# A change to a kernel

A Trainium2 kernel in raw Bass. Each change is traced through the code before it is run; then its result is given, and at the end why.

## The kernel

This version passes the check below. Parts that the changes do not touch are left out, as marked.

~~~python
from contextlib import ExitStack
import concourse.bass as bass
from concourse import mybir
ALU = mybir.AluOpType
ACT = mybir.ActivationFunctionType
AX = mybir.AxisListType
F32 = mybir.dt.float32
F32R = mybir.dt.float32r
F16 = mybir.dt.float16
BF16 = mybir.dt.bfloat16
I32 = mybir.dt.int32
U32 = mybir.dt.uint32
P = 128
# ... lines 14 to 17 left out
def block_kernel(nc, word_ids, type_ids, pos_ids, word_emb, pos_emb, type_emb, gamma, beta,
# ... lines 19 to 21 left out
    C = word_emb.shape[1]
    T = word_ids.shape[1]
    H = logit_scale.shape[0]
    D = C // H
    L = out.shape[0]
    NPOS = P // L
    E = b_g2.shape[0]
    HD = C // E
# ... lines 30 to 33 left out
    U = L // 2
    NQKV = 3 * C
    NW2 = 3 * C + G1
    DA = D + 1
    WIDE = 3
    ctx = ExitStack()
    with ctx:
        def sb(name, shape, dt=F32):
            return ctx.enter_context(nc.sbuf_tensor(name, shape, dt))
        def pb(name, shape, dt=F32):
            return ctx.enter_context(nc.psum_tensor(name, shape, dt))
        def sem(name):
            return ctx.enter_context(nc.semaphore(name))
        def two(name, shape, dt=F32):
            return [sb(f"{name}{i}", shape, dt) for i in range(2)]
# ... lines 49 to 51 left out
        pos_row_i = sb("pos_row_i", [P, T * P], I32)
# ... lines 53 to 61 left out
        ident = sb("ident", [P, P])
        ident_h = sb("ident_h", [P, P], F16)
        ident_b = sb("ident_b", [P, P], BF16)
# ... lines 65 to 80 left out
        wp_f = sb("wp_f", [P, 2, C])
# ... lines 82 to 85 left out
        causal = sb("causal", [P, 2, P], BF16)
        conv_c = sb("conv_c", [HD, 4])
# ... lines 88 to 113 left out
        qks = two("qks", [P, 2 * H, 4 * D], F16)
# ... lines 115 to 118 left out
        vaug = two("vaug", [P, H + WIDE - 1, DA])
# ... lines 120 to 124 left out
        psA = pb("psA", [P, 512])
        psB = pb("psB", [P, 512])
        psC = pb("psC", [P, 512])
        psD = pb("psD", [P, 512])
        psS = pb("psS", [P, 2, 512])
        psT = pb("psT", [P, 2, 512])
# ... lines 131 to 146 left out
        s_one = sem("ones_columns")
# ... lines 148 to 174 left out
        s_ul = sem("unit_lo")
# ... lines 176 to 194 left out
        p_st = two("p_st", [P, 2, 6])
        p_mv = two("p_mv", [P, 2, 2])
        p_ve = two("p_ve", [P, 2])
        p_rs = two("p_rs", [P, 2])
# ... lines 199 to 207 stand in the diff
        g_lb = sb("g_lb", [P, L * E])
        g_nm = sb("g_nm", [P, L])
        g_df = sb("g_df", [P, L * E])
        g_ex = sb("g_ex", [P, L * E])
        g_sm = sb("g_sm", [P, L])
        g_rs = sb("g_rs", [P, L])
        g_g = sb("g_g", [P, L * E])
        g_mn = sb("g_mn", [P, L, 2])
        g_kp = sb("g_kp", [P, L, E])
        g_ks = sb("g_ks", [P, L])
        g_eg = sb("g_eg", [P, L * E])
        g_ek = sb("g_ek", [P, L * E])
# ... lines 220 to 234 stand in the diff
        q_st = sem("p_stats")
        q_rs = sem("p_rstd")
        q_xn = sem("p_xn_done")
        q_xT = sem("p_x_transposed")
# ... lines 239 to 242 left out
        q_qe = sem("p_qk_copied")
        q_cv = sem("p_conv")
        q_rl = sem("p_relu")
        q_vc = sem("p_v_copied")
        q_gp = sem("p_gate_products")
# ... lines 248 to 254 stand in the diff
        q_pT = sem("p_p_transposed")
        q_pa = sem("p_pt_copied_act")
# ... lines 257 to 265 stand in the diff
        pX = [psA, psB]
        pQ = [psT, psS]
# ... lines 268 to 276 stand in the diff
                eng.wait_ge(s, value)
        def steps(eng, stages, n, last, enter=None):
            lo = last + 2
            hi = lo + (n - lo) // 2 * 2
            def one(s):
                stages(s, s % 2, lambda off: 0 <= s - off < n)
            for s in range(lo):
                one(s)
            if enter:
                enter()
            with eng.Fori(lo, hi - 1, 2) as s:
                for k in range(2):
# ... lines 289 to 294 stand in the diff
        pvo = pvw[:, 0:H, :]
        @block.sync
        def _(sp):
            sp.dma_start(ids_w[:], word_ids).then_inc(s_ids, 16)
            sp.dma_start(pos_row_i[:], pos_ids.partition_broadcast(P)).then_inc(s_tabs, 16)
# ... lines 300 to 304 left out
            sp.dma_start(wi_f[CB:CB + 1, 1, :], b_in.unsqueeze(0)).then_inc(s_win, 16)
# ... lines 306 to 308 left out
            sp.dma_start(wo_f[CB:CB + 1, 1, :], b_out.unsqueeze(0)).then_inc(s_wop, 16)
            hs16 = head_scale.rearrange("h a b -> h (a b)")
            sp.dma_start(hs_col[:, 0:1], hs16[0:P // D, :].unsqueeze(1).broadcast_to([P // D, D, 1])).then_inc(s_wop, 16)
            sp.dma_start(hs_col[0:CB, 1:2], hs16[P // D:H, :].unsqueeze(1).broadcast_to([H - P // D, D, 1])).then_inc(s_wop, 16)
            sp.dma_start(wp_f[:, 0, :], w_p[0:P, :]).then_inc(s_wop, 16)
            sp.dma_start(wp_f[0:CB, 1, :], w_p[P:C, :]).then_inc(s_wop, 16)
            sp.dma_start(wp_f[CB:CB + 1, 1, :], b_p.unsqueeze(0)).then_inc(s_wop, 16)
            for dst, src in ((slice(0, 2 * C), w_qk), (slice(3 * C, NW2), w_g1)):
                sp.dma_start(w2_f[:, 0, dst], src[0:P, :]).then_inc(s_w2, 16)
                sp.dma_start(w2_f[0:CB, 1, dst], src[P:C, :]).then_inc(s_w2, 16)
            for e in range(E):
                dst = slice(2 * C + e * HD, 2 * C + (e + 1) * HD)
                sp.dma_start(w2_f[:, 0, dst], w_v[e, 0:P, :]).then_inc(s_w2, 16)
                sp.dma_start(w2_f[0:CB, 1, dst], w_v[e, P:C, :]).then_inc(s_w2, 16)
            sp.dma_start(w2_f[CB:CB + 1, 1, 0:2 * C], b_qk.unsqueeze(0)).then_inc(s_w2, 16)
            sp.dma_start(w2_f[CB:CB + 1, 1, 2 * C:3 * C], b_v.rearrange("e d -> (e d)").unsqueeze(0)).then_inc(s_w2, 16)
            sp.dma_start(w2_f[CB:CB + 1, 1, 3 * C:NW2], b_g1.unsqueeze(0)).then_inc(s_w2, 16)
            sp.dma_start(conv_c[:, 0:3], conv_w.rearrange("c a k -> c (a k)")).then_inc(s_w2, 16)
            sp.dma_start(conv_c[:, 3:4], conv_b.unsqueeze(1)).then_inc(s_w2, 16)
            sp.dma_start(wg2_b[:].rearrange("p e g -> p (e g)"), w_g2.rearrange("e g -> (e g)").partition_broadcast(P)).then_inc(s_w2, 16)
            sp.dma_start(bg2_b[:], b_g2.partition_broadcast(P)).then_inc(s_w2, 16)
            def store_h1(t, b):
                wait(sp, s_h1, t + 1)
                sp.dma_start(h_scratch[bass.ts(t, P), :], h1t[b][:]).then_inc(s_st1[b], 16)
            def stages(s, b, on):
                if on(6):
                    store_h1(s - 6, b)
            src = h_scratch.rearrange("(n l) c -> n l c", l=L)
            def load_rows(t0, t1, signal):
                for b in range(2):
                    sp.wait_ge(s_st1[b], 16 * ((t1 + 1 - b) // 2))
                rows = slice(NPOS * t0, NPOS * t1)
                sp.dma_start(hb[rows, :, :], src[rows, :, :]).then_inc(signal, 16)
# ... lines 342 to 347 left out
            def store_out(u, b):
                wait(sp, q_o, u + 1)
                sp.dma_start(out[bass.ds(2 * u, 2), :, :].rearrange("a n c -> n a c"), p_o[b]).then_inc(s_out[b], 16)
# ... lines 351 to 354 left out
            for b in range(2):
                sp.wait_ge(s_out[b], 16 * (U // 2))
        @block.gpsimd
        def _(pool):
            pool.iota(iota_p[:], pattern=[[0, 1]], base=0, channel_multiplier=1,
                      allow_small_or_imprecise_dtypes=True).then_inc(s_pc, 1)
            pool.memset(ident[:], 0.0).then_inc(s_pc, 1)
# ... lines 362 to 365 left out
            def gather(t):
                pool.indirect_dma_start(
                    word[:, t, :], None, word_emb,
                    bass.IndirectOffsetOnAxis(ids_w[:, t:t + 1].bitcast(U32), 0)).then_inc(s_word[min(t, LO)], 16)
# ... lines 370 to 373 left out
            pool.affine_select(out=own_pos[:], in_=own_pos[:], compare_op=ALU.is_ge, fill=0.0, base=0,
                               pattern=[[-L, NPOS]], channel_multiplier=1).then_inc(s_pc, 1)
            pool.wait_ge(s_pc, 5)
            pool.affine_select(out=own_pos[:], in_=own_pos[:], compare_op=ALU.is_ge, fill=0.0, base=L - 1,
                               pattern=[[L, NPOS]], channel_multiplier=-1).then_inc(s_own, 1)
# ... lines 379 to 381 left out
            def mask_rows(p):
                pool.wait_ge(s_zero, 6)
                r0 = 64 * p + J
                pool.affine_select(out=mm_own[:, p, :], in_=mm_own[:, p, :], compare_op=ALU.is_ge, fill=0.0,
                                   base=L * r0, pattern=[[1, P]], channel_multiplier=-L).then_inc(s_mm, 1)
# ... lines 387 to 390 left out
                pool.affine_select(out=mm_own[:, p, :], in_=mm_own[:, p, :], compare_op=ALU.is_ge, fill=0.0,
                                   base=L - 1 - L * r0, pattern=[[-1, P]], channel_multiplier=L).then_inc(s_mm, 1)
# ... lines 393 to 395 left out
            def causal_mask():
                pool.affine_select(out=causal[:], in_=causal[:], compare_op=ALU.is_ge, fill=CAUSAL_OFF, base=0,
# ... lines 398 to 402 left out
            def rnorm(t, b):
# ... lines 404 to 409 left out
                pool.tensor_tensor(rnk[b][:], rno[b][:], qk_scale[:], ALU.mult).then_inc(s_rn, 1)
            def unit_lo(t, b):
                wait(pool, s_uh, 2 * t + 2)
                u = unit[b][:].rearrange("p (h d) -> p h d", d=D)
                pool.tensor_tensor(qks[b][:, 0:H, D:2 * D], u[:, 0:H, :], qks[b][:, 0:H, 0:D], ALU.subtract).then_inc(s_ul, 1)
                pool.tensor_tensor(qks[b][:, H:2 * H, 2 * D:3 * D], u[:, H:2 * H, :], qks[b][:, H:2 * H, 0:D], ALU.subtract).then_inc(s_ul, 1)
            pool.wait_ge(s_zero, 4)
            def stages(s, b, on):
                if on(1):
                    wait(pool, s_nd, 2 * s)
                    rstd(ve2[1 - b], rs2[1 - b], mv2[1 - b], eps[:, 0:1], s_ln2, s - 1)
                filling = isinstance(s, int) and s < LAST - 1
                if not filling and on(2):
                    rnorm(s - 2, b)
                if on(0):
                    wait(pool, s_e1, 4 * s + 4)
                    rstd(ve1[b], rs1[b], mv1[b], eps[:, 2:3], s_ln1, s)
                if filling and on(2):
                    rnorm(s - 2, b)
                if on(3):
                    unit_lo(s - 3, 1 - b)
                if isinstance(s, int) and s < LO:
                    if s == 0:
                        mask_rows(0)
                        causal_mask()
                    if s == 1:
# ... lines 436 to 441 stand in the diff
                wait(pool, q_lg, u - 1)
                pool.tensor_tensor(p_rw[b][:], p_rl[b][:].unsqueeze(2).broadcast_to([P, 2, E, G1]),
                                   wg2_b[:].unsqueeze(1).broadcast_to([P, 2, E, G1]), ALU.mult).then_inc(q_gp, 1)
            def rstd2(u, b):
                wait(pool, q_st, 4 * u + 4)
# ... lines 447 to 474 stand in the diff
            act.dma_start(ids_t[:], type_ids).then_inc(s_tabs, 16)
            act.dma_start(gamma_b[:], gamma.partition_broadcast(P)).then_inc(s_misc, 16)
            act.dma_start(beta_b[:], beta.partition_broadcast(P)).then_inc(s_misc, 16)
            act.dma_start(lscale[:], logit_scale.rearrange("h a b -> (h a b)").partition_broadcast(P)).then_inc(s_misc, 16)
            act.wait_ge(s_qsc, 1)
            act.activation(qk_scale[:, 0:H], lscale_min[:], ACT.Exp).then_inc(s_qsc, 1)
            act.wait_ge(s_win, 48)
            act.activation(wi_hi[:], wi_f[:], ACT.Copy).then_inc(s_wh, 1)
            def late_setup():
                act.wait_ge(s_w2, 16 * 17)
                act.activation(w2_hi[:], w2_f[:], ACT.Copy).then_inc(s_w2h, 1)
            def x_hi(t, b):
                wait(act, s_xT, t + 1)
                wait(act, s_qkv, t - 1)
                act.activation(xt_hi[b][:].rearrange("p a n -> p (a n)"), psA[:, 2 * P:4 * P], ACT.Copy).then_inc(s_hi, 1)
            def copy_qk(t, b):
                wait(act, s_qk, t + 1)
                wait(act, s_unit, t - 1)
                act.activation(qkf[b][:], psC[:, 0:2 * C], ACT.Copy).then_inc(s_qc, 1)
            def squares(t, b):
                wait(act, s_qkv, t + 1)
                wait(act, s_va, t - 1)
                act.activation(vnew[b][:], psD[:, 0:C], ACT.Copy).then_inc(s_v, 1)
# ... lines 498 to 500 left out
            def unit_hi(t, b, of_k):
# ... lines 502 to 506 left out
                if of_k:
                    to = qks[b][:, H:2 * H, 0:2 * D].rearrange("p h (a x) -> p h a x", x=D)
                else:
                    to = qks[b][:, 0:H, :].rearrange("p h (a x) -> p h a x", x=2 * D)[:, :, :, 0:D]
                act.activation(to, u[:, of_k * H:(of_k + 1) * H, :].unsqueeze(2).broadcast_to([P, H, 2, D]), ACT.Copy).then_inc(s_uh, 1)
            def copy_qkt(t, b, g):
                wait(act, s_tr, 3 * t + g + 1)
                wait(act, s_st, 3 * (t - 2) + g + 1)
                act.activation(qkt[b][:, g, :, :].rearrange("p a n -> p (a n)"), trb, ACT.Copy).then_inc(s_qkt, 1)
            def copy_max(t, b):
                wait(act, s_mT, t + 1)
                wait(act, s_st, 3 * (t - 1))
                act.activation(nmt[b][:], mtb, ACT.Copy).then_inc(s_nmt, 1)
            def exps(t, b, g):
                wait(act, s_st, 3 * t + g + 1)
                wait(act, s_pv, 3 * (t - 2) + g + 1)
                act.activation(et[b][:, 2 * g:2 * g + 2, :, :].rearrange("q j p c -> q p j c"),
                               psT[:, :, 0:2 * P].rearrange("q p (j c) -> q p j c", j=2),
                               ACT.Exp, scale=1.0 / KEY_SCALE).then_inc(s_ex, 1)
            def copy_ot(t, b):
                wait(act, s_oT, t + 1)
                wait(act, s_pr, t - 1)
                act.activation(ot[b][:].rearrange("p a n -> p (a n)"), psA[:, 2 * P:4 * P], ACT.Copy).then_inc(s_ot, 1)
            def stages(s, b, on):
                for g in range(NG):
                    if on(5):
                        exps(s - 5, 1 - b, g)
                    if g == 0 and on(2):
                        squares(s - 2, b)
                    if g == 2 and on(1):
                        x_hi(s - 1, 1 - b)
                    if on(4):
                        copy_qkt(s - 4, b, g)
                    if g > 0 and on(3):
                        unit_hi(s - 3, 1 - b, g - 1)
                if on(1):
                    copy_qk(s - 1, 1 - b)
                if on(4):
                    copy_max(s - 4, b)
                if on(5):
                    copy_ot(s - 5, 1 - b)
                if isinstance(s, int) and s == LAST:
                    late_setup()
            steps(act, stages, T, LAST)
            def p_hi(u, b):
                wait(act, q_xT, u + 1)
                wait(act, q_vg, u - 1)
# ... lines 554 to 575 stand in the diff
                if on(2):
                    p_qkcopy(s - 2, b)
                    p_vgcopy(s - 2, b)
            act.wait_ge(s_w2, 16 * 17)
            steps(act, stages2, U, 3)
            def gate_exp():
                act.wait_ge(q_gd, 3)
                act.activation(g_ex[:], g_df[:], ACT.Exp).then_inc(q_ga, 1)
# ... lines 584 to 618 stand in the diff
            dve.memset(w2_f[:, 1, :], 0.0).then_inc(s_zero, 1)
            dve.memset(wo_f[:, 1, :], 0.0)
            dve.memset(wp_f[:, 1, :], 0.0)
            dve.memset(hs_col[:], 1.0).then_inc(s_zero, 1)
# ... lines 623 to 627 left out
            dve.tensor_copy(ident_h[:], ident[:]).then_inc(s_id, 1)
            dve.tensor_copy(ident_b[:], ident[:]).then_inc(s_id, 1)
            for b in range(2):
                dve.memset(qks[b][:].rearrange("p h x -> p (h x)").bitcast(U32), 0)
                dve.memset(nmx[b][:].bitcast(U32), 0)
            dve.memset(mm_own[:], MASK_K).then_inc(s_zero, 1)
            dve.memset(mm_sel[:], 0.0).then_inc(s_zero, 1)
            dve.memset(causal[:], 0.0).then_inc(s_zero, 1)
            for b in range(2):
# ... lines 637 to 648 stand in the diff
                for b in range(2):
                    for h0_, f in ((0, MASK_Q), (H, MASK_K)):
                        dve.tensor_scalar(qks[b][:, h0_:h0_ + H, 3 * D:3 * D + NPOS],
                                          own_pos[:].unsqueeze(1).broadcast_to([P, H, NPOS]), f, None, ALU.mult).then_inc(s_qm, 1)
                    dve.memset(qks[b][:, 0:H, 3 * D + NPOS:3 * D + NPOS + 1], -MASK_Q).then_inc(s_qm, 1)
                    dve.memset(qks[b][:, H:2 * H, 3 * D + NPOS:3 * D + NPOS + 1], MASK_K).then_inc(s_qm, 1)
                    for p in range(2):
                        o = 64 * p + J
                        dve.tensor_scalar(nmx[b][:, o:o + NPOS], own_pos[:], MASK_Q, None, ALU.mult).then_inc(s_qm, 1)
# ... lines 658 to 671 left out
            def early_setup():
                dve.wait_ge(s_misc, 16 * 3)
                dve.tensor_scalar(lscale_min[:], lscale[:], LOG_SCALE_MAX, None, ALU.min).then_inc(s_qsc, 1)
                dve.memset(qk_scale[:, H:2 * H], KEY_SCALE).then_inc(s_qsc, 1)
                dve.wait_ge(s_wh, 1)
                dve.tensor_tensor(wi_lo[:], wi_f[:], wi_hi[:].bitcast(F32), ALU.subtract).then_inc(s_wl, 1)
            def mask_sums():
# ... lines 679 to 681 left out
                dve.tensor_tensor(mm_lhs[:], mm_sel[:], mm_sum[:].unsqueeze(1).broadcast_to([P, J, P]), ALU.add).then_inc(s_mm, 1)
            def late_setup():
                dve.wait_ge(s_wop, 16 * 8)
                for c in range(2):
                    dve.tensor_scalar(wo_s[:, c, :], wo_f[:, c, :], hs_col[:, c:c + 1], None, ALU.mult).then_inc(s_ws, 1)
# ... lines 687 to 689 left out
            def build_onehot(t, b):
                wait(dve, s_pos, t - 1)
                dve.tensor_scalar(onehot[b][:], pos_row_i[:, bass.ts(t, P)], iota_p[:, 0:1], None, ALU.is_equal).then_inc(s_oh, 1)
            def embed(t, b):
# ... lines 694 to 697 left out
                dve.scalar_tensor_tensor(emb_a[b][:], type_diff[:], type_f[:, bass.ds(t, 1)],
                                         word[:, bass.ds(t, 1), :].rearrange("p a c -> p (a c)"), ALU.mult, ALU.add).then_inc(s_e1, 1)
                if not isinstance(t, int) or t >= 1:
                    stats2_end(t - 1, 1 - b)
            def embed_rows(t, b):
                wait(dve, s_e1, 4 * t + 1)
                wait(dve, s_pos, t + 1)
                dve.tensor_tensor(emb_b[b][:], emb_a[b][:], psA[:, 0:C], ALU.add).then_inc(s_e1, 1)
# ... lines 706 to 711 left out
            def centre(t, b):
                wait(dve, s_e1, 4 * t + 4)
                dve.scalar_tensor_tensor(nrg[b][:], emb_b[b][:], mv1[b][:, 0:1], gamma_b[:], ALU.subtract, ALU.mult).then_inc(s_aff, 1)
            def normalise(t, b):
                wait(dve, s_ln1, 2 * t + 2)
                wait(dve, s_aff, 2 * t + 1)
                dve.scalar_tensor_tensor(h0[:, bass.ds(t, 1), :].rearrange("p a c -> p (a c)"), nrg[b][:], rs1[b][:, 0:1], beta_b[:],
                                         ALU.mult, ALU.add).then_inc(s_aff, 1)
# ... lines 720 to 722 left out
            def stats2(t, b):
                if isinstance(t, int):
                    stats2_waits(t)
                dve.bn_stats(st2[b][:], h0[:, bass.ds(t, 1), :].rearrange("p a c -> p (a c)")).then_inc(s_nd, 1)
# ... lines 727 to 755 left out
            def maxima(t, b, g):
# ... lines 757 to 759 left out
                dve.tensor_reduce(dst, psS[:, :, 0:2 * P].rearrange("q p (j c) -> q p j c", j=2), AX.X, ALU.max,
                                  negate=True).then_inc(s_mx, 1)
            def attn_out(t, b):
                wait(dve, s_pv, 3 * t + 3)
                dve.reciprocal(rsum[b][:].unsqueeze(2), pvo[:, :, D:DA]).then_inc(s_rc, 1)
                wait(dve, s_rc, t + 1)
                wait(dve, s_oT, t - 1)
                dve.tensor_tensor(oa[b][:, 0:C].rearrange("p (h d) -> p h d", d=D), pvo[:, :, 0:D],
                                  rsum[b][:].unsqueeze(2).broadcast_to([P, H, D]), ALU.mult).then_inc(s_oa, 1)
            def residual(t, b):
# ... lines 770 to 772 left out
                dve.tensor_tensor(h1t[b][:], psA[:, 0:C], h0[:, bass.ds(t, 1), :].rearrange("p a c -> p (a c)"), ALU.add).then_inc(s_h1, 1)
            dve.wait_ge(s_pc, 1)
            dve.wait_ge(s_misc, 16 * 3)
            def stages(s, b, on):
# ... lines 777 to 817 left out
                if isinstance(s, int):
# ... lines 819 to 823 left out
                    if s == T + 1:
                        w2_setup()
            steps(dve, stages, T, LAST, lambda: dve.wait_ge(s_word[LO], 16 * (T - LO)))
            def p_stats(u, b):
                for a in range(2):
                    dve.bn_stats(p_st[b][:, a, :], hb[:, bass.ds(2 * u + a, 1), :].rearrange("p a c -> p (a c)")).then_inc(q_st, 1)
# ... lines 830 to 834 left out
            def p_norm(u, b):
                wait(dve, q_rs, 2 * u + 2)
                wait(dve, q_xT, u - 1)
                for a in range(2):
                    dve.tensor_scalar(p_xn[b][:, a, 0:C], hb[:, bass.ds(2 * u + a, 1), :].rearrange("p a c -> p (a c)"), p_mv[b][:, a, 0:1],
                                      p_rs[b][:, a:a + 1], ALU.subtract, ALU.mult).then_inc(q_xn, 1)
            def p_lo(u, b):
                wait(dve, q_hi, u + 1)
                dve.tensor_tensor(p_xl[b][:].rearrange("p a n -> p (a n)"), pX[b][:],
# ... lines 844 to 851 stand in the diff
            def p_logits(u, b):
                wait(dve, q_gp, u + 1)
                dve.tensor_reduce(g_lg[:, bass.ds(2 * E * u, 2 * E)], p_rw[b][:].rearrange("p a e g -> p (a e) g"), AX.X, ALU.add).then_inc(q_lg, 1)
            def stages2(s, b, on):
# ... lines 856 to 871 left out
            steps(dve, stages2, U, 3)
            def three(x):
                return x.rearrange("p (a e) -> p a e", e=E)
            def bc(x):
                return x.unsqueeze(2).broadcast_to([P, L, E])
            def gate_softmax():
                dve.wait_ge(q_lg, U)
                dve.tensor_tensor(three(g_lb[:]), three(g_lg[:]), bg2_b[:].unsqueeze(1).broadcast_to([P, L, E]), ALU.add).then_inc(q_gd, 1)
                dve.wait_ge(q_gd, 1)
                dve.tensor_reduce(g_nm[:], three(g_lb[:]), AX.X, ALU.max, negate=True).then_inc(q_gd, 1)
                dve.wait_ge(q_gd, 2)
                dve.tensor_tensor(three(g_df[:]), three(g_lb[:]), bc(g_nm[:]), ALU.add).then_inc(q_gd, 1)
            def gate_probs():
                dve.wait_ge(q_ga, 1)
                dve.tensor_reduce(g_sm[:], three(g_ex[:]), AX.X, ALU.add).then_inc(q_gd, 1)
                dve.wait_ge(q_gd, 4)
                dve.reciprocal(g_rs[:], g_sm[:]).then_inc(q_gd, 1)
                dve.wait_ge(q_gd, 5)
                dve.tensor_tensor(three(g_g[:]), three(g_ex[:]), bc(g_rs[:]), ALU.mult).then_inc(q_gd, 1)
            def gate_keep():
                g3 = three(g_g[:])
                dve.wait_ge(q_gd, 6)
                dve.tensor_tensor(g_mn[:], g3[:, :, 1:3], g3[:, :, 0:2], ALU.min).then_inc(q_gd, 1)
                dve.wait_ge(q_gd, 7)
                dve.tensor_tensor(g_kp[:, :, 0:1], g3[:, :, 0:1], g_mn[:, :, 1:2], ALU.is_ge).then_inc(q_gd, 1)
                dve.tensor_tensor(g_kp[:, :, 2:3], g3[:, :, 2:3], g_mn[:, :, 0:1], ALU.is_gt).then_inc(q_gd, 1)
                dve.wait_ge(q_gd, 9)
                dve.tensor_tensor(g_ks[:].unsqueeze(2), g_kp[:, :, 0:1], g_kp[:, :, 2:3], ALU.add).then_inc(q_gd, 1)
                dve.wait_ge(q_gd, 10)
                dve.tensor_scalar(g_kp[:, :, 1:2], g_ks[:].unsqueeze(2), -1.0, 2.0, ALU.mult, ALU.add).then_inc(q_gd, 1)
            def gate_weights():
                dve.wait_ge(q_gd, 11)
                dve.wait_ge(q_ga, 2)
                dve.tensor_tensor(three(g_ek[:]), three(g_eg[:]), g_kp[:], ALU.mult).then_inc(q_gd, 1)
                dve.wait_ge(q_gd, 12)
                dve.tensor_reduce(g_es[:], three(g_ek[:]), AX.X, ALU.add).then_inc(q_gd, 1)
                dve.wait_ge(q_gd, 13)
# ... lines 909 to 934 stand in the diff
                    wait(dve, s_out[b], (u - b) * 8)
                dve.tensor_tensor(p_o[b], pR.rearrange("p (a n) -> p a n", a=2), hb[:, bass.ds(2 * u, 2), :], ALU.add).then_inc(q_o, 1)
# ... lines 937 to 947 stand in the diff
                if on(0):
# ... lines 949 to 960 stand in the diff
            def keep_warm(bank, n, width=P):
                for _ in range(n):
                    pe.matmul(bank[:, 0:width], ident_h[:], keep_in[:, 0:width], start=True, stop=True)
            pe.wait_ge(s_pc, 3)
            pe.wait_ge(s_id, 3)
            keep_warm(psT[:, 0, :], 60)
            pe.wait_ge(s_pp, 4)
            def pos_rows(t, b):
                wait(pe, s_oh, t + 1)
                wait(pe, s_h1, t - 5)
                for k in range(3):
                    m = pe.matmul(psA[:, 0:C], onehot[b][:], pos_parts[:, k, :], start=(k == 0), stop=(k == 2))
                m.then_inc(s_pos, 1)
            def x_transpose(t, b):
                wait(pe, s_xn, t + 1)
                wait(pe, s_e1, 4 * (t + 1) + 2 if not isinstance(t, int) else 4 * min(t + 1, T - 1) + 2)
                wait(pe, s_h1, t - 4)
                for c in range(2):
                    m = pe.transpose(psA[:, (c + 2) * P:(c + 3) * P], xn[b][:, c * P:(c + 1) * P], ident[:])
# ... lines 980 to 983 left out
            def qk_product(t, b):
                wait(pe, s_lo, t + 1)
                wait(pe, s_qc, t)
                if isinstance(t, int) and t == 0:
                    pe.wait_ge(s_wl, 1)
                    pe.wait_ge(s_one, 2)
                for x, w, first, last in qkv_parts(b):
                    m = pe.matmul(psC[:, 0:2 * C], x, w[:, 0:2 * C], start=first, stop=last)
                m.then_inc(s_qk, 1)
            def v_product(t, b):
                wait(pe, s_v, t)
                wait(pe, s_oa, t - 3)
                for x, w, first, last in qkv_parts(b):
                    m = pe.matmul(psD[:, 0:C], x, w[:, 2 * C:3 * C], start=first, stop=last)
                m.then_inc(s_qkv, 1)
            def transposes(t, b, g):
                wait(pe, s_ul, 2 * t + 2)
# ... lines 1001 to 1003 left out
                for i in range(4):
                    h0_ = (i // 2) * H + 4 * g + 2 * (i % 2)
# ... lines 1006 to 1031 left out
            def weighted(t, b, g):
                wait(pe, s_ex, 3 * t + g + 1)
                if g == 0:
                    wait(pe, s_v, t + 4 if not isinstance(t, int) else min(t + 4, T))
# ... lines 1036 to 1041 left out
            def out_transpose(t, b):
                wait(pe, s_oa, t + 1)
                wait(pe, s_lo, t + 5 if not isinstance(t, int) else min(t + 5, T))
# ... lines 1045 to 1055 left out
            def stages(s, b, on):
# ... lines 1057 to 1076 left out
                if isinstance(s, int) and 0 < s < 5:
                    keep_warm(psT[:, 0, :], 14)
# ... lines 1079 to 1082 left out
                if isinstance(s, int) and 0 < s < 5:
                    keep_warm(psT[:, 0, :], 14)
                if on(1):
                    qk_product(s - 1, 1 - b)
                elif isinstance(s, int) and s > T:
                    wait(pe, s_qc, T)
                    keep_warm(psC, 12)
# ... lines 1090 to 1095 left out
                if isinstance(s, int) and s in WARM_END:
                    wait(pe, s_qc, s)
                    keep_warm(psC, WARM_END[s])
                if isinstance(s, int) and s > T:
                    keep_warm(psC, 6)
                if on(5):
                    out_transpose(s - 5, 1 - b)
            steps(pe, stages, T, LAST)
            keep_warm(psC, 30, 4 * P)
            def p_xT(u, b):
                wait(pe, q_xn, 2 * u + 2)
                if isinstance(u, int) and u == 0:
                    pe.wait_ge(s_h1, T)
                    pe.wait_ge(s_w2l, 1)
                    pe.wait_ge(s_cz, 1)
                wait(pe, q_lo, u - 1)
                for c in range(2):
                    for a in range(2):
                        o = 256 * c + P * a
                        m = pe.transpose(pX[b][:, o:o + P], p_xn[b][:, a, c * P:(c + 1) * P], ident[:])
# ... lines 1116 to 1122 stand in the diff
                for i in range(3):
                    o = pQ[b][:, i // 2, 256 * (i % 2):256 * (i % 2) + 256]
                    for k in range(n):
                        x, w = parts[k // 2]
                        m = pe.matmul(o, w[:, k % 2, i * P:(i + 1) * P], x[:, k % 2, :], start=(k == 0), stop=(k == n - 1))
# ... lines 1128 to 1134 left out
            def stages2(s, b, on):
                if on(1):
                    p_xT(s - 1, 1 - b)
                if isinstance(s, int) and s == 1:
                    keep_warm(psC, 9, 4 * P)
# ... lines 1140 to 1215 stand in the diff
def kernel(**inputs):
    import numpy as _np
    import concourse.bacc as _bacc
    from concourse import mybir as _mybir
# ... lines 1220 to 1225 left out
    laid = {
        'word_ids': by_tile(a['x']).reshape(-1, 128).T,
        'type_ids': by_tile(a['mask_BS_i1_0']).reshape(-1, 128).T,
# ... lines 1229 to 1231 left out
        'w_in': a['L0_attn_in_proj_weight'].T, 'b_in': a['L0_attn_in_proj_bias'],
        'logit_scale': a['L0_attn_logit_scale'], 'head_scale': a['L0_attn_head_scale'],
        'w_out': a['L0_attn_out_w'].T, 'b_out': a['L0_attn_out_b'],
# ... lines 1235 to 1239 left out
    laid['w_g2'] = a['L0_ffn_Wg2'].T
# ... lines 1241 to 1255 left out
~~~

## The check

Each version is built for the chip and then run in the instruction-level simulator with its race detector on. The run must end, and the outputs must be finite and agree with the reference within bounds. A version can fail by a data race, a semaphore race, a deadlock, NaN or inf, wrong values, a read of memory that it has not written, or a refusal by the build. The simulator fills memory that was never written with NaN and refuses most reads of bytes that still belong to an earlier tile. The race detector takes semaphore waits and drains, with what follows from them, as order. Queue order serves between TensorE's matmuls and transposes, except in the row-tile case below; on another engine it does not order a compute instruction's write after an earlier compute instruction's read, whatever the distance. It also counts as data races, when nothing orders them, two engines on one PSUM bank and 32-partition quadrant, reads included; two matmuls from different row tiles of one tiling mode into one bank and quadrant; and two Pool instructions in which different Q7 cores both read or both write the same 16 partitions, the cores being counted from each operand's start partition. A wait on an engine's compute instruction covers its earlier compute instructions. Most reads of SBUF or PSUM bytes last written under another tensor's name are refused, padding included.

## Change 1, to the kernel above

~~~diff
--- before.py
+++ after.py
@@ -199,9 +199,11 @@
         p_xn = two("p_xn", [P, 2, 2 * P])
         p_xh = two("p_xh", [P, 2, 2 * P], F32R)
         p_xl = two("p_xl", [P, 2, 2 * P], F32R)
-        qk_all = sb("qk_all", [P, U, 4, 2 * P])
+        q_all = sb("q_all", [P, U, 2 * P])
+        q2_all = sb("q2_all", [P, U, P])
+        k_bd = sb("k_bd", [P, U, 3, 2 * P])
         q0_raw = [pos_row_i[0:HD, 2 * P * i:2 * P * (i + 1)].bitcast(F32) for i in range(2)]
-        v_all = sb("v_all", [P, U * 2 * E, HD + 1])
+        v_all = sb("v_all", [P, U * 2 * E, HD])
         p_rl = two("p_rl", [P, 2, G1])
         p_rw = two("p_rw", [P, 2, E, G1])
         g_lg = sb("g_lg", [P, L * E])
@@ -220,15 +222,13 @@
         g_es = sb("g_es", [P, L])
         g_er = sb("g_er", [P, L])
         g_w = sb("g_w", [P, L * E])
-        qs = [x[:] for x in p_xn]
-        q2s = [pos_row_i[0:HD, 2 * P * (2 + i):2 * P * (3 + i)].bitcast(F32) for i in range(2)]
         p_nm = two("p_nm", [P, E, 2])
         p_ex = [x[:, 0:E].rearrange("p e a n -> p (e a) n") for x in et]
         p_pt = [x[:, E:2 * E].rearrange("p e a n -> p (e a) n") for x in et]
         p_ri = two("p_ri", [P, 2 * E])
         p_fc = two("p_fc", [P, 2 * E])
-        p_y = two("p_y", [P, 2, 2 * P])
-        p_yt = [x[:].rearrange("p h x -> p (h x)").bitcast(F32)[:, 0:4 * P].rearrange("p (c n) -> p c n", c=2) for x in qks]
+        p_sum = two("p_sum", [P, 2 * E])
+        p_yt = two("p_yt", [P, 2, 2 * P])
         p_o = [x[:].rearrange("p (a n) -> p a n", a=2) for x in qkf]
         q_early = sem("p_rows_loaded_early")
         q_late = sem("p_rows_loaded_late")
@@ -248,7 +248,7 @@
         q_lg = sem("p_gate_logits")
         q_gd = sem("gate_dve")
         q_ga = sem("gate_exps")
-        q_qs = sem("p_queries_copied")
+        q_kz = sem("p_key_blocks_zeroed")
         q_sc = sem("p_scores")
         q_nm = sem("p_max")
         q_ex = sem("p_exp")
@@ -257,9 +257,9 @@
         q_pd = sem("p_pt_copied_dve")
         q_pv = sem("p_pv")
         q_fc = sem("p_factor")
-        q_y = sem("p_y_done")
-        q_yT = sem("p_y_transposed")
-        q_yt = sem("p_yt_copied")
+        q_pn = sem("p_p_normalised")
+        q_yt = sem("p_y_copied_act")
+        q_yd = sem("p_y_copied_dve")
         q_pr = sem("p_proj")
         q_o = sem("p_out_made")
         s_out = [sem(f"out_stored_{i}") for i in range(2)]
@@ -268,9 +268,9 @@
         pV = [psC, psD]
         pS = [psB[:, 0:2 * P], psS[:, 0, 0:2 * P], psS[:, 1, 0:2 * P]]
         pP = [psC, psD]
-        pO = psT[:, 0, 0:2 * E * (HD + 1)].rearrange("p (i d) -> p i d", d=HD + 1)
+        pY0 = psT[:, 0, 0:2 * P]
+        pY1 = psA[0:HD, 0:2 * P]
         pR = psT[:, 1, 0:2 * C]
-        pY = psA
         block = ctx.enter_context(nc.Block())
         def wait(eng, s, value):
             if not isinstance(value, int) or value > 0:
@@ -289,6 +289,9 @@
                     stages(s + k, (lo + k) % 2, lambda off: True)
             for s in range(hi, n + last):
                 one(s)
+        def unrolled(stages, n, last):
+            for s in range(n + last):
+                stages(s, s % 2, lambda off: 0 <= s - off < n)
         trb = psB[:, 256:512].bitcast(F16)
         mtb = psB[:, 0:64].bitcast(F16)
         pvw = psD[:, 256:256 + (H + WIDE - 1) * DA].rearrange("p (h d) -> p h d", d=DA)
@@ -436,6 +439,10 @@
                         mask_rows(1)
                     for t in LATER_WORDS[s]:
                         gather(t)
+                if isinstance(s, int) and s == T + 2:
+                    pool.wait_ge(s_ul, 2 * T)
+                    pool.memset(k_bd[:], 0.0).then_inc(q_kz, 1)
+                    pool.wait_ge(q_kz, 1)
             steps(pool, stages, T, LAST)
             def gate(u, b):
                 wait(pool, q_rl, u + 1)
@@ -447,28 +454,13 @@
                 pool.tensor_tensor(p_ve[b][:], p_mv[b][:, :, 1:2].rearrange("p a o -> p (a o)"), eps[:, 0:2], ALU.add).then_inc(q_rs, 1)
                 wait(pool, q_rs, 2 * u + 1)
                 pool.tensor_tensor(p_rs[b][:], p_ve[b][:], minus_half[:, 0:2], ALU.pow).then_inc(q_rs, 1)
-            def p_queries(u, b):
-                if isinstance(u, int) and u == 0:
-                    pool.wait_ge(q_xT, U)
-                wait(pool, q_sc, 3 * (u - 1))
-                wait(pool, q_qe, 6 * u + 5)
-                wait(pool, q_cv, 2 * u + 2)
-                at = bass.ds(u, 1)
-                pool.tensor_copy(qs[b], qk_all[:, at, 0:2, :].rearrange("p o x n -> p (o x) n")).then_inc(q_qs, 1)
-                pool.tensor_copy(q2s[b], qk_all[0:HD, at, 2, :].rearrange("p o n -> p (o n)")).then_inc(q_qs, 1)
             pool.wait_ge(s_w2, 16 * 17)
             def stages2(s, b, on):
                 if on(0):
                     rstd2(s, b)
-                if isinstance(s, int) and s > U:
-                    p_queries(s - U - 1, (s - U - 1) % 2)
                 if on(2):
                     gate(s - 2, b)
             steps(pool, stages2, U, 3)
-            def stages3(s, b, on):
-                if not isinstance(s, int) or s > 1:
-                    p_queries(s, b)
-            steps(pool, stages3, U, 0)
         @block.scalar
         def _(act):
             act.dma_start(pos_tab[:], pos_emb).then_inc(s_tabs, 16)
@@ -554,22 +546,33 @@
                 act.activation(p_xh[b][:].rearrange("p a n -> p (a n)"), pX[b][:], ACT.Copy).then_inc(q_hi, 1)
             def p_qkcopy(u, b):
                 wait(act, q_qk, u + 1)
-                to = qk_all[:, bass.ds(u, 1), :, :].rearrange("p o x n -> p (o x) n")
+                at = bass.ds(u, 1)
+                q = q_all[:, at, :].rearrange("p o n -> p (o n)")
+                q2 = q2_all[:, at, :].rearrange("p o n -> p (o n)")
+                k = k_bd[:, at, :, :].rearrange("p o x n -> p (o x) n")
+                k01 = pQ[b][:, 0, 2 * P:4 * P].rearrange("p (a n) -> p a n", a=2)
+                k2 = pQ[b][HD:P, 1, 0:2 * P]
                 f = float(HD) ** -0.5
+                if isinstance(u, int) and u == 0:
+                    act.wait_ge(q_kz, 1)
                 wait(act, q_cv, 2 * (u - 1))
                 act.activation(q0_raw[b], pQ[b][0:HD, 0, 0:2 * P], ACT.Copy).then_inc(q_qe, 1)
-                act.activation(to[0:HD, 0, :], pQ[b][0:HD, 0, 0:2 * P], ACT.Identity, bias=conv_c[:, 3:4], scale=conv_c[:, 1:2]).then_inc(q_qe, 1)
-                act.activation(to[HD:P, 0, :], pQ[b][HD:P, 0, 0:2 * P], ACT.Copy).then_inc(q_qe, 1)
-                act.activation(to[:, 1, :], pQ[b][:, 0, 2 * P:4 * P], ACT.Copy, scale=f).then_inc(q_qe, 1)
-                act.activation(to[0:HD, 2, :], pQ[b][0:HD, 1, 0:2 * P], ACT.Copy).then_inc(q_qe, 1)
-                act.activation(to[0:HD, 3, :], pQ[b][HD:P, 1, 0:2 * P], ACT.Copy, scale=f).then_inc(q_qe, 1)
+                act.activation(q[0:HD, :], pQ[b][0:HD, 0, 0:2 * P], ACT.Identity, bias=conv_c[:, 3:4], scale=conv_c[:, 1:2]).then_inc(q_qe, 1)
+                act.activation(q[HD:P, :], pQ[b][HD:P, 0, 0:2 * P], ACT.Copy).then_inc(q_qe, 1)
+                for e in range(2):
+                    r = slice(HD * e, HD * (e + 1))
+                    act.activation(k[r, 0:2, P * e:P * (e + 1)], k01[r, :, :], ACT.Copy, scale=f).then_inc(q_qe, 1)
+                for a in range(2):
+                    r = slice(HD * a, HD * (a + 1))
+                    act.activation(q2[r, :], pQ[b][0:HD, 1, P * a:P * (a + 1)], ACT.Copy).then_inc(q_qe, 1)
+                    act.activation(k[r, 2, P * a:P * (a + 1)], k2[:, P * a:P * (a + 1)], ACT.Copy, scale=f).then_inc(q_qe, 1)
             def p_vgcopy(u, b):
                 wait(act, q_vg, u + 1)
                 wait(act, q_gp, u - 1)
                 vg = pV[b][:, 0:2 * (C + G1)].rearrange("p (a n) -> p a n", a=2)
                 act.activation(p_rl[b][:], vg[:, :, C:C + G1], ACT.Relu).then_inc(q_rl, 1)
                 for a in range(2):
-                    act.activation(v_all[:, bass.ds((2 * u + a) * E, E), 0:HD], vg[:, a, 0:C].rearrange("p (e d) -> p e d", e=E), ACT.Copy).then_inc(q_vc, 1)
+                    act.activation(v_all[:, bass.ds((2 * u + a) * E, E), :], vg[:, a, 0:C].rearrange("p (e d) -> p e d", e=E), ACT.Copy).then_inc(q_vc, 1)
             def stages2(s, b, on):
                 if on(1):
                     p_hi(s - 1, 1 - b)
@@ -584,35 +587,38 @@
             def gate_exp_again():
                 act.wait_ge(q_gd, 6)
                 act.activation(g_eg[:], g_g[:], ACT.Exp).then_inc(q_ga, 1)
-            def p_exp(u, b, e):
-                wait(act, q_nm, 3 * u + e + 1)
+            def p_exp(u, b, g):
+                wait(act, q_nm, 3 * u + g + 1)
                 wait(act, q_pT, 2 * (u - 1))
-                act.activation(p_ex[b][:, 2 * e, :], pS[e][:, 0:P], ACT.Exp, bias=p_nm[b][:, e, 0:1])
-                act.activation(p_ex[b][:, 2 * e + 1, :], pS[e][:, P:2 * P], ACT.Exp, bias=p_nm[b][:, e, 1:2]).then_inc(q_ex, 1)
+                for i in range(2):
+                    a, e = (g, i) if g < 2 else (i, 2)
+                    k = E * a + e
+                    m = act.activation(p_ex[b][:, k, :], pS[g][:, i * P:(i + 1) * P], ACT.Exp, bias=p_nm[b][:, g, i:i + 1],
+                                       accum_out=p_sum[b][:, k:k + 1])
+                m.then_inc(q_ex, 1)
             def p_ptcopy(u, b):
                 wait(act, q_pT, 2 * u + 1)
                 wait(act, q_pv, u - 1)
                 act.activation(p_pt[b][:, 0:3, :].rearrange("p a n -> p (a n)"), pP[0][:, 0:3 * P], ACT.Copy).then_inc(q_pa, 1)
             def p_ytcopy(u, b):
-                wait(act, q_yT, u + 1)
+                wait(act, q_pv, u + 1)
                 wait(act, q_pr, u - 1)
-                act.activation(p_yt[b].rearrange("p a n -> p (a n)"), pY[:], ACT.Copy).then_inc(q_yt, 1)
+                act.activation(p_yt[b][:, 0, :], pY0, ACT.Copy).then_inc(q_yt, 1)
             def stages3(s, b, on):
-                if isinstance(s, int) and s == 0:
+                if s == 0:
                     gate_exp()
                 if on(0):
                     p_exp(s, b, 0)
-                if on(2):
-                    p_ytcopy(s - 2, b)
-                if on(0):
                     p_exp(s, b, 1)
                 if on(1):
                     p_ptcopy(s - 1, 1 - b)
                 if on(0):
                     p_exp(s, b, 2)
-                if isinstance(s, int) and s == 0:
+                if s == 0:
                     gate_exp_again()
-            steps(act, stages3, U, 2)
+                if on(1):
+                    p_ytcopy(s - 1, 1 - b)
+            unrolled(stages3, U, 2)
         @block.vector
         def _(dve):
             dve.memset(wi_f[:, 1, :], 0.0).then_inc(s_zero, 1)
@@ -637,12 +643,11 @@
                 for tile in (xn[b], oa[b]):
                     dve.memset(tile[:, C:C + 1], 1.0)
                     dve.memset(tile[:, C + 1:2 * P], 0.0)
-                for tile in (p_xn[b], p_y[b]):
-                    dve.memset(tile[:, :, C:C + 1], 1.0)
-                    dve.memset(tile[:, :, C + 1:2 * P], 0.0)
+                dve.memset(p_xn[b][:, :, C:C + 1], 1.0)
+                dve.memset(p_xn[b][:, :, C + 1:2 * P], 0.0)
+                dve.memset(p_yt[b][HD:HD + 1, 1, :], 1.0)
                 dve.memset(vaug[b][:, 0:H, D:DA], 1.0)
-                dve.memset(vaug[b][:, H:H + WIDE - 1, :], 0.0)
-                dve.memset(v_all[:, b * L * E // 2:(b + 1) * L * E // 2, HD:HD + 1], 1.0).then_inc(s_one, 1)
+                dve.memset(vaug[b][:, H:H + WIDE - 1, :], 0.0).then_inc(s_one, 1)
             dve.wait_ge(s_own, 1)
             dve.wait_ge(s_zero, 7)
             def mask_columns():
@@ -844,8 +849,8 @@
                                   p_xh[b][:].bitcast(F32).rearrange("p a n -> p (a n)"), ALU.subtract).then_inc(q_lo, 1)
             def p_conv(u, b):
                 q0 = q0_raw[b].rearrange("p (a n) -> p a n", a=2)
-                c = qk_all[0:HD, bass.ds(u, 1), 0, :].rearrange("p o (a n) -> p (o a) n", a=2)
-                wait(dve, q_qe, 6 * u + 2)
+                c = q_all[0:HD, bass.ds(u, 1), :].rearrange("p o (a n) -> p (o a) n", a=2)
+                wait(dve, q_qe, 9 * u + 2)
                 dve.scalar_tensor_tensor(c[:, :, 1:P], q0[:, :, 0:P - 1], conv_c[:, 0:1], c[:, :, 1:P], ALU.mult, ALU.add).then_inc(q_cv, 1)
                 wait(dve, q_cv, 2 * u + 1)
                 dve.scalar_tensor_tensor(c[:, :, 0:P - 1], q0[:, :, 1:P], conv_c[:, 2:3], c[:, :, 0:P - 1], ALU.mult, ALU.add).then_inc(q_cv, 1)
@@ -909,26 +914,27 @@
                 dve.reciprocal(g_er[:], g_es[:]).then_inc(q_gd, 1)
                 dve.wait_ge(q_gd, 14)
                 dve.tensor_tensor(three(g_w[:]), three(g_ek[:]), bc(g_er[:]), ALU.mult).then_inc(q_gd, 1)
-            def p_max(u, b, e):
-                wait(dve, q_sc, 3 * u + e + 1)
+            def p_max(u, b, g):
+                wait(dve, q_sc, 3 * u + g + 1)
                 wait(dve, q_ex, 3 * (u - 1))
-                dve.tensor_reduce(p_nm[b][:, e, :], pS[e].rearrange("p (a n) -> p a n", n=P), AX.X, ALU.max, negate=True).then_inc(q_nm, 1)
+                dve.tensor_reduce(p_nm[b][:, g, :], pS[g].rearrange("p (a n) -> p a n", n=P), AX.X, ALU.max, negate=True).then_inc(q_nm, 1)
             def p_ptcopy(u, b):
                 wait(dve, q_pT, 2 * u + 2)
                 wait(dve, q_pv, u - 1)
                 dve.tensor_copy(p_pt[b][:, 3:6, :].rearrange("p a n -> p (a n)"), pP[1][:, 0:3 * P]).then_inc(q_pd, 1)
-            def p_outs(u, b):
+            def p_weigh(u, b):
+                wait(dve, q_ex, 3 * u + 3)
+                dve.reciprocal(p_ri[b][:], p_sum[b][:]).then_inc(q_fc, 1)
+                wait(dve, q_fc, 2 * u + 1)
+                if u == 0:
+                    dve.wait_ge(q_gd, 15)
+                dve.tensor_tensor(p_fc[b][:], p_ri[b][:], g_w[:, 2 * E * u:2 * E * (u + 1)], ALU.mult).then_inc(q_fc, 1)
+                wait(dve, q_fc, 2 * u + 2)
+                dve.tensor_tensor(p_ex[b], p_ex[b], p_fc[b][:].unsqueeze(2).broadcast_to([P, 2 * E, P]), ALU.mult).then_inc(q_pn, 1)
+            def p_ytcopy(u, b):
                 wait(dve, q_pv, u + 1)
-                dve.reciprocal(p_ri[b][:].unsqueeze(2), pO[:, :, HD:HD + 1]).then_inc(q_fc, 1)
-                wait(dve, q_fc, 2 * u + 1)
-                if isinstance(u, int) and u == 0:
-                    dve.wait_ge(q_gd, 15)
-                dve.tensor_tensor(p_fc[b][:], p_ri[b][:], g_w[:, bass.ds(2 * E * u, 2 * E)], ALU.mult).then_inc(q_fc, 1)
-                wait(dve, q_fc, 2 * u + 2)
-                wait(dve, q_yT, u - 1)
-                dve.tensor_tensor(p_y[b][:, :, 0:C].rearrange("p a (e d) -> p a e d", e=E),
-                                  pO[:, :, 0:HD].rearrange("p (a e) d -> p a e d", a=2),
-                                  p_fc[b][:].rearrange("p (a e) -> p a e", a=2).unsqueeze(3).broadcast_to([P, 2, E, HD]), ALU.mult).then_inc(q_y, 1)
+                wait(dve, q_pr, u - 1)
+                dve.tensor_copy(p_yt[b][0:HD, 1, :], pY1).then_inc(q_yd, 1)
             def p_residual(u, b):
                 wait(dve, q_pr, u + 1)
                 if not isinstance(u, int) or u >= 2:
@@ -937,11 +943,11 @@
             def stages3(s, b, on):
                 if on(0):
                     p_max(s, b, 0)
-                if isinstance(s, int) and s == 0:
+                if s == 0:
                     gate_probs()
                 if on(0):
                     p_max(s, b, 1)
-                if isinstance(s, int) and s == 0:
+                if s == 0:
                     gate_keep()
                 if on(1):
                     p_ptcopy(s - 1, 1 - b)
@@ -949,12 +955,14 @@
                     p_max(s, b, 2)
                 if on(2):
                     p_residual(s - 2, b)
-                if isinstance(s, int) and s == 0:
+                if s == 0:
                     gate_weights()
-                if on(1):
-                    p_outs(s - 1, 1 - b)
+                if on(0):
+                    p_weigh(s, b)
+                if on(1):
+                    p_ytcopy(s - 1, 1 - b)
             gate_softmax()
-            steps(dve, stages3, U, 2)
+            unrolled(stages3, U, 2)
         @block.tensor
         def _(pe):
             WARM_END = {4: 10, 5: 0}
@@ -1116,7 +1124,7 @@
                 m.then_inc(q_xT, 1)
             def p_qkv(u, b):
                 wait(pe, q_lo, u + 1)
-                wait(pe, q_qe, 6 * (u - 1))
+                wait(pe, q_qe, 9 * (u - 1))
                 wait(pe, q_vc, 2 * (u - 1))
                 parts = [(p_xh[b], w2_hi), (p_xh[b], w2_lo), (p_xl[b], w2_hi)]
                 n = len(parts) * 2
@@ -1140,76 +1148,64 @@
                 if on(2):
                     p_qkv(s - 2, b)
             steps(pe, stages2, U, 3)
-            def p_scores(u, b, e):
-                wait(pe, q_ex, 3 * (u - 1) + e + 1 if not isinstance(u, int) or u else 0)
-                pe.matmul(pS[e], ident_b[:], causal[:].rearrange("p a n -> p (a n)"), start=True, stop=True, skip_group_check=True)
-                qk = qk_all[:, bass.ds(u, 1), :, :].rearrange("p o x n -> p (o x) n")
-                wait(pe, q_qs, 2 * u + (2 if e == 2 else 1))
-                for a in range(2):
-                    col = slice(a * P, (a + 1) * P)
-                    lhs = (qs[b][0:HD, 0, col], qs[b][HD:P, 0, col], q2s[b][:, col])[e]
-                    rhs = (qs[b][0:HD, 1, col], qs[b][HD:P, 1, col], qk[0:HD, 3, col])[e]
-                    m = pe.matmul(pS[e][:, col], lhs, rhs, start=False, stop=True, skip_group_check=True)
-                m.then_inc(q_sc, 1)
+            def p_scores(u, g):
+                wait(pe, q_ex, 3 * (u - 1) + g + 1)
+                pe.matmul(pS[g], ident_b[:], causal[:].rearrange("p a n -> p (a n)"), start=True, stop=True, skip_group_check=True)
+                q = q_all[:, u, g * P:(g + 1) * P] if g < 2 else q2_all[:, u, :]
+                pe.matmul(pS[g], q, k_bd[:, u, g, :], start=False, stop=True, skip_group_check=True).then_inc(q_sc, 1)
             def p_pT(u, b):
+                wait(pe, q_pn, u + 1)
+                wait(pe, q_pa, u)
+                wait(pe, q_pd, u)
                 for i in range(2 * E):
-                    if i % 2 == 0:
-                        wait(pe, q_ex, 3 * u + i // 2 + 1)
-                    if i == 0:
-                        wait(pe, q_pa, u)
-                        wait(pe, q_pd, u)
                     m = pe.transpose(pP[i // 3][:, (i % 3) * P:(i % 3 + 1) * P], p_ex[b][:, i, :], ident[:])
                     if i % 3 == 2:
                         m.then_inc(q_pT, 1)
             def p_pv(u, b):
                 wait(pe, q_pa, u + 1)
                 wait(pe, q_pd, u + 1)
-                wait(pe, q_y, u)
-                for i in range(2 * E):
-                    k = (i % 2) * E + i // 2
-                    m = pe.matmul(pO[:, k, :], p_pt[b][:, i, :], v_all[:, bass.ds(2 * E * u + k, 1), :].rearrange("p o d -> p (o d)"), start=True, stop=True)
+                wait(pe, q_yt, u)
+                wait(pe, q_yd, u)
+                for e in range(E):
+                    for a in range(2):
+                        col = slice(a * P, (a + 1) * P)
+                        k = E * a + e
+                        o = pY1[:, col] if e == 2 else pY0[HD * e:HD * (e + 1), col]
+                        m = pe.matmul(o, v_all[:, 2 * E * u + k, :], p_pt[b][:, k, :], start=True, stop=True)
                 m.then_inc(q_pv, 1)
-            def p_yT(u, b):
-                wait(pe, q_y, u + 1)
-                wait(pe, q_yt, u)
-                for c in range(2):
-                    for a in range(2):
-                        o = 256 * c + P * a
-                        m = pe.transpose(pY[:, o:o + P], p_y[b][:, a, c * P:(c + 1) * P], ident[:])
-                m.then_inc(q_yT, 1)
             def p_project(u, b):
                 wait(pe, q_yt, u + 1)
+                wait(pe, q_yd, u + 1)
                 wait(pe, q_o, u)
                 for a in range(2):
-                    for c in range(2):
-                        m = pe.matmul(pR[:, a * C:(a + 1) * C], p_yt[b][:, c, a * P:(a + 1) * P], wp_f[:, c, :], start=(c == 0), stop=(c == 1))
+                    for c, rows in ((0, P), (1, HD + 1)):
+                        m = pe.matmul(pR[:, a * C:(a + 1) * C], p_yt[b][0:rows, c, a * P:(a + 1) * P], wp_f[0:rows, c, :],
+                                      start=(c == 0), stop=(c == 1))
                 m.then_inc(q_pr, 1)
             def stages3(s, b, on):
                 if on(0):
-                    p_scores(s, b, 0)
-                    p_scores(s, b, 1)
-                if isinstance(s, int) and s < 2:
+                    p_scores(s, 0)
+                    p_scores(s, 1)
+                if s < 2:
+                    keep_warm(psA, 14)
+                if on(1):
+                    p_pT(s - 1, 1 - b)
+                if on(0):
+                    p_scores(s, 2)
+                if s < 2:
                     keep_warm(psA, 14)
                 if on(2):
-                    p_yT(s - 2, b)
-                if on(1):
-                    p_pT(s - 1, 1 - b)
-                if on(0):
-                    p_scores(s, b, 2)
-                if isinstance(s, int) and s == 0:
-                    keep_warm(psA, 14)
-                if isinstance(s, int) and s == 1:
-                    keep_warm(psA, 14)
-                if on(2):
+                    if s == U + 1:
+                        keep_warm(psC, 12)
                     p_project(s - 2, b)
                 if on(1):
                     p_pv(s - 1, 1 - b)
             pe.wait_ge(q_lo, U)
             keep_warm(psA, 20)
             pe.wait_ge(q_cv, 2 * U)
-            pe.wait_ge(q_qe, 6 * U)
+            pe.wait_ge(q_qe, 9 * U)
             pe.wait_ge(q_vc, 2 * U)
-            steps(pe, stages3, U, 2)
+            unrolled(stages3, U, 2)
 _INS = ['word_ids', 'type_ids', 'pos_ids', 'word_emb', 'pos_emb', 'type_emb', 'gamma', 'beta',
         'w_in', 'b_in', 'logit_scale', 'head_scale', 'w_out', 'b_out', 'w_qk', 'b_qk', 'w_v', 'b_v',
         'conv_w', 'conv_b', 'w_g1', 'b_g1', 'w_g2', 'b_g2', 'w_p', 'b_p']
~~~

### Trace

1. Hunks in order.
 - Allocations: `qk_all` becomes `q_all`, `q2_all`, `k_bd`; `v_all` loses its ones column.
 - `qs`, `q2s`, `p_y` go; `p_sum` and a real `p_yt` come.
 - Semaphores: `q_qs`, `q_y`, `q_yT` out; `q_kz`, `q_pn`, `q_yd` in; `q_yt` kept.
 - PSUM: `pO`, `pY` become `pY0` (psT bank 0) and `pY1` (psA, partitions 0-63).
 - `unrolled` replaces `steps` for stages3 on ACT, DVE and PE.
 - Pool: a memset of `k_bd`; `p_queries` removed.
 - ACT: `p_qkcopy` with nine increments, `p_exp` with `accum_out`, a half-size `p_ytcopy`.
 - DVE: memsets, `p_conv`, `p_weigh`, `p_ytcopy`.
 - PE: scores, transposes, PV transposed, `p_yT` removed, project with 65 rows.

2. Shapes. `p_nm` holds E groups and `p_max` fills groups 0 to 2, so E=3; `CB` is used as C-P and `HD` as the second chunk's height. With C=192, HD=64 and CB=64. Growth per unit: old 4*2P*4=4096 bytes; new 1024+512+3072=4608, so +512U. `v_all` shrinks by 24U, `p_sum` adds 48, and `p_yt` replaces `p_y` byte for byte. The growth is a few KiB for a plausible U; most other sizes are left out, so no total can be formed.

3. Zeroing of `k_bd`. Pool does `pool.memset(k_bd[:], 0.0).then_inc(q_kz, 1)` at s == T+2. Is that trip reached as an int? `steps` ends its Fori at hi <= T and runs T..T+LAST-1 in Python; stages with on(6) elsewhere put LAST at 6, so T+2 is reached. The preceding wait on `s_ul` of 2*T is met by `unit_lo(T-1)`, run earlier in the same trip. ACT waits `q_kz` >= 1 before its first copy, so the memset precedes every key write. One increment meets both waits.

4. `p_qkcopy` counts. Increments: q0_raw 1, Identity 2, upper q 3, two in the e loop 5, four in the a loop 9. `wait(dve, q_qe, 9 * u + 2)` covers exactly q0_raw and the Identity copy of unit u. `wait(pe, q_qe, 9 * (u - 1))` means unit u-2 fully copied, the previous user of pQ[b]. `wait(act, q_cv, 2 * (u - 1))` frees q0_raw[b] from unit u-2. The final `9 * U` agrees.

5. Contents. pQ: bank 0 columns 0-255 hold q of heads 0 and 1, columns 256-511 k of heads 0 and 1, bank 1 columns 0-255 q of head 2 on partitions 0-63 and k of head 2 on 64-127. `k[r, 0:2, P*e:P*(e+1)]` takes k01[r, a, :], so for slot a, rows of head e sit in column block e. With `q_all[:, u, g*P:...]` the product's column block i is head i for a=g. For slot 2, rows r(a) of `q2` and `k` pair token group a with block a. Off-diagonal blocks are the zeros of step 3, and every byte of `q_all` and `q2_all` is written (rows 0-63 and 64-127). ACT copies across starts 0 and 64 in 64 rows; the removed `to[0:HD, 3, :]` from `pQ[b][HD:P...]` had that form. Layout agrees.

6. Scores bits. The causal matmul has start=True over 256 columns, setting those bits on all quadrants; the second adds without start. Both are K=128, one row tile. Reuse: `wait(pe, q_ex, 3 * (u - 1) + g + 1)`: for u=0 all values are <= 0; for u=1, g=0 it is 1, after exp(0,0). DVE's `p_max` precedes ACT's `p_exp` through `q_nm`, so the two never read one bank together; psB, psS 0 and psS 1 are separate banks.

7. `p_exp`. g<2 gives (a,e)=(g,i), g=2 gives (i,2), and k=3a+e spans 0..5 once, so `p_sum` columns are all written. The Trainium skill says the accumulator output sums the fp32 results along the free dimension of an ACTIVATE. Increment on the second instruction covers the first.

8. `p_weigh`. Waits `q_ex` 3u+3, then reciprocal, `q_fc` 2u+1, multiply by g_w[6u:6u+6], index (2u+a)*3+e = 6u+k, `q_fc` 2u+2, then the in-place product. Is p_fc[b] rewritten for u=2 while unit 0's product may still read it? `q_ex` 9 needs exp(2), which waited `q_pT` 2, whose transposes waited `q_pn` 1. Ordered. The same chain frees p_sum[b] and p_ex[b]; p_ri[b] is freed by the earlier `q_fc` wait. The two SBUF inputs both start at partition 0, so the cross-quadrant hang does not arise.

9. `p_pT`, copies, `p_pv`. pT(u) waits `q_pn` u+1 and `q_pa`, `q_pd` u. p_pt[b] is freed by `q_pv` u-1. Stationary v_all[:, 6u+k, :] is keys by 64; moving p_pt is keys by queries; output 64 by 128, transposed y. Heads 0 and 1 land on partitions 0-63 and 64-127 of psT bank 0, head 2 on psA 0-63. Do successive start=True matmuls in one bank hurt? The Trainium skill's PSUM page says the start clears bits, not data, and nothing accumulates here. They are column tiles with full rows, so no row-tile conflict.

10. Bank sharing. psT bank 0: PE writes, ACT reads; pv(u) waits `q_yt` u. psA: PE and DVE, `q_yd` u. psT bank 1: project waits `q_o` u. Warm-ups on psA occur at s=0 and s=1 before pv(0) at the end of s=1; none later. Warm-up on psC at s=U+1 follows PE's `q_pa` U wait in pv(U-1). Entry to stages3 has `q_lo` U, `q_qe` 9U and `q_vc` 2U, covering earlier ACT and DVE readers of these banks.

11. `p_yt` row 64. `dve.memset(p_yt[b][HD:HD + 1, 1, :], 1.0)` is earlier on DVE than `q_yd`; a wait covers earlier instructions. Rows 65-127 of chunk 1 are not read, since `rows` is HD+1=65, and wp_f row 64 is b_p. DVE passed its `s_wop` 16*8 wait before, so wp_f is ordered too. 65 rows start at partition 0 and need more than a 64-row tile, so both chunks use the same row tile. Reuse of p_yt[b] waits `q_pr` u-1, that is project(u-2). `s_one` still gets 2, now from the vaug memset, after the others.

12. Deadlock test. s=0: PE scores 0,1; DVE max0, then gate_probs on `q_ga` 1 from ACT's first instruction; max1, gate_keep, max2; ACT exp(0,2), then gate_exp_again on `q_gd` 6; gate_weights on `q_ga` 2; weigh(0). s=1: PE scores, pT(0) on `q_pn` 1, score 2, pv(0) on both copies; ACT and DVE ptcopy(0) before exp 2 and max 2, ytcopy last. Middle s: project(s-2) needs ytcopies from trip s-1, residual(s-2) then runs before weigh(s). Last s=U+1: project(U-1), residual(U-1). No cycle.

13. Removed waits. `p_queries` waited on `q_xT`, `q_sc`, `q_qe`, `q_cv` and PE waited `q_qs`; PE's direct waits for `q_cv` 2U and `q_qe` 9U ahead of stages3 cover the writes of both q and k. `qs` no longer overwrites p_xn, nor `p_yt` qks, so those hazards leave.

14. Weighing. The riskiest new access is ACT's nonzero key write over Pool's memset, closed by `act.wait_ge(q_kz, 1)`; next is p_fc reuse, closed by the `q_pn` to `q_pT` to `q_ex` chain. No fault was met; SBUF space, which cannot be summed, stays the residual doubt. Expected: the version passes.

Verdict before the run: it passes the check (chance of passing: 84 in 100).

### Result

The version passed the check. It also gave the right result on a Trainium2 chip.

## Why change 1 passed

A near version failed with a data race:

~~~text
RaceCondition: Serialization hazard (Pool instruction with Q7 core 4 writing SBUF partitions 64-79 then Pool instruction with Q7 core 0 writing SBUF partitions 64-79): the earlier instruction is Pool instruction #164 and engine Pool is only synchronized with Pool instructions through #162 when the current instruction issues; two Q7 cores both reading, or both writing, the same 16 SBUF partitions at the same time can corrupt data and hang the Pool engine (seen on trn2 hardware). Make the Pool engine wait for the earlier instruction's completion before it issues the current one.
Earlier instruction:
[cut]
~~~

From that version to this one:

~~~diff
--- before.py
+++ after.py
@@ -441,6 +441,7 @@
                         gather(t)
                 if isinstance(s, int) and s == T + 2:
-                    pool.memset(k_bd[0:HD, :, :, P:2 * P], 0.0).then_inc(q_kz, 1)
-                    pool.memset(k_bd[HD:P, :, :, 0:P], 0.0).then_inc(q_kz, 1)
+                    pool.wait_ge(s_ul, 2 * T)
+                    pool.memset(k_bd[:], 0.0).then_inc(q_kz, 1)
+                    pool.wait_ge(q_kz, 1)
             steps(pool, stages, T, LAST)
             def gate(u, b):
@@ -554,5 +555,5 @@
                 f = float(HD) ** -0.5
                 if isinstance(u, int) and u == 0:
-                    act.wait_ge(q_kz, 2)
+                    act.wait_ge(q_kz, 1)
                 wait(act, q_cv, 2 * (u - 1))
                 act.activation(q0_raw[b], pQ[b][0:HD, 0, 0:2 * P], ACT.Copy).then_inc(q_qe, 1)
~~~

The easiest place to break was Pool's zeroing of `k_bd`. The rule comes from the check's text, and the message agrees: Q7 cores are counted from each operand's start partition, and two Pool instructions in which different cores write the same 16 partitions must be ordered, by a wait or an explicit drain.

The near version split the memset. `k_bd[0:HD, ...]` starts at partition 0, but `k_bd[HD:P, ...]` starts at 64, so its core 0 writes partitions 64-79. The message sets that against core 4 of instruction #164, while Pool was synchronized only through #162. The first half-memset covers 0-63 and cannot be the core 4 writer. The earlier instruction is likely the last `unit_lo` subtraction into `qks`, which starts at 0 and runs just before in the same trip.

Here `pool.memset(k_bd[:], 0.0)` starts at partition 0, so core 4 again owns 64-79, as in `unit_lo`. In addition `pool.wait_ge(s_ul, 2 * T)` waits out both subtractions of all T tiles, and `pool.wait_ge(q_kz, 1)` finishes the memset before later Pool work. Which of these alone would suffice was not run. `act.wait_ge(q_kz, 1)` matches the single increment and keeps the zeros ahead of the key copies.

The trace in hindsight. The forecast was right. Step 3 decided the riskiest place: it quoted the memset, the `s_ul` wait of 2*T and ACT's `q_kz` wait. It closed only Pool against ACT, though. It did not ask which Q7 core writes which partitions against the neighbouring `unit_lo`, the fault the near version met, and it counted the wait after the memset ("One increment meets both waits") without using it as order on Pool. Step 14 repeats that narrower reason.

Recounted: nine `q_qe` increments per unit, 4096 to 4608 bytes per unit, k covering 0 to 5 once, 65 rows in chunk 1.

Step 3 puts LAST at 6, and step 2 guesses a plausible U; the definition of LAST is left out, and `U = L // 2` is printed without a value for L. The result settles the open doubt over SBUF space.

To carry over. When a Pool memset is added or split by partitions, count the Q7 cores from each operand's start partition against the neighbouring Pool instructions, and look for a completion wait or an explicit drain wherever different cores write the same 16 partitions.
